# Channel attention over depthwise-convolved features, then a gated mixture of experts

A Trainium2 kernel in raw Bass, and a series of changes to it. Each change is traced through the code, then its result is given.

The kernel takes sixteen images as eight pairs through a software pipeline of turns -1 to 9, with turns 3 to 6 in a device loop. Turn `i` normalises pair `i + 1`, convolves pair `i`, attends in pair `i - 1`, and runs the gate and first expert layer for the pairs before that. TensorE works from high and low parts of the data into eight PSUM banks, ScalarE copies and applies activations, VectorE does statistics, depthwise taps and gating, and GpSimd does powers and low parts. A tail transposes the gate coefficients, spreads them over the hidden rows in `bank[0]` to `bank[2]`, and finishes the second expert layer. Counted semaphores order all engines and DMAs, with banks reused under release counts such as `hid_free`, `qk_taken` and `rk_taken`.

## The inputs

The reference program's inputs, by name, type and shape:

~~~text
x: float32 [16, 96, 16, 16]
L0_conv_w_qkv: float32 [288, 96]
L0_conv_w_dw: float32 [288, 1, 3, 3]
L0_conv_w_proj: float32 [96, 96]
L0_conv_temperature: float32 [1, 8, 1, 1]
L1_conv_gate_w: float32 [96, 4]
L1_conv_gate_b: float32 [4]
L1_conv_w1: float32 [4, 96, 96]
L1_conv_b1: float32 [4, 96]
L1_conv_w2: float32 [4, 96, 96]
L1_conv_b2: float32 [4, 96]
~~~

## The kernel

This version passes the check below. Parts that the changes do not touch are left out, as marked.

~~~python
from contextlib import ExitStack
import concourse.bass as bass
from concourse import mybir
ALU = mybir.AluOpType
ACT = mybir.ActivationFunctionType
AX = mybir.AxisListType
F32 = mybir.dt.float32
F16 = mybir.dt.float16
BF16 = mybir.dt.bfloat16
B, C, H, W = 16, 96, 16, 16
HW = H * W
PAIRS = B // 2
T = 2 * HW
TILES = T // 128
TAPS = 9
HEADS = 8
D = C // HEADS
GROUP = C // 32
EXPERTS = 4
ED = EXPERTS * C
MT = ED // 128
QK = 2 * C
GN_EPS = 1e-5
L2_EPS = 1e-12
X_SCALE = 16.0
W_SCALE = 16.0
TINY = 1e-20
URANK = 6
U = 2 * URANK
VP = W + 1
VROWS = 2 * H + 1
PLAIN = 3
PACKS = 6
CONSTS = [("ident", 128), ("avg", C), ("dev", C), ("head", C), ("slot", D), ("tri", 16),
          ("sel", 2), ("part", 3)]
CONST_AT = {}
# ... lines 37 to 40 left out
CONST_W = _at
def build(nc, x, w_qkv, w_dw, w_proj, temperature, gate_w, gate_b, w1, b1, w2, b2, consts, out):
    ctx = ExitStack()
    with ctx:
        def sb(name, shape, dt=F32):
            return ctx.enter_context(nc.sbuf_tensor(name, shape, dt))
        def sem(name):
            return ctx.enter_context(nc.semaphore(name))
        cst = sb("cst", [128, CONST_W])
        def const(name, parts):
            a, b = CONST_AT[name]
            return cst[0:parts, a:b]
# ... lines 53 to 127 left out
        hidden = sb("hidden", [128, PAIRS, MT, T])
        logits = sb("logits", [128, PAIRS, TILES, EXPERTS])
        NT = PAIRS * TILES
        EARLY = (PAIRS - 2) * TILES
# ... lines 132 to 160 left out
        spread = sb("spread", [U, ED], BF16)
        bias_hi = sb("bias_hi", [U, C], BF16)
        bias_rest = sb("bias_rest", [U, C])
        bias_mid = sb("bias_mid", [U, C], BF16)
        bias_lo = sb("bias_lo", [U, C], BF16)
        bias32 = sb("bias32", [U, C])
        bias_a = sb("bias_a", [U, C])
        bias_b = sb("bias_b", [U, C])
        bias_c = sb("bias_c", [U, C])
        bias_d = sb("bias_d", [U, C])
        bias_u = sb("bias_u", [U, C], BF16)
        h_mixed = [sb(f"h_mixed{p}", [128, MT, T]) for p in range(2)]
        out_sb = [sb(f"out_sb{p}", [C, T]) for p in range(2)]
        bank = [ctx.enter_context(nc.psum_tensor(f"bank{n}", [128, 512], F32)) for n in range(8)]
        qk_ps = bank[0:2]
        v_ps = bank[2]
        sc_ps = bank[3]
        small_ps = bank[4]
        out_ps = bank[5]
        hid_ps = [bank[2], bank[6], bank[7]]
        y_ps = bank[6:8]
        uT_bank = [sc_ps, out_ps, sc_ps, sc_ps]
        MEAN, DEVI, VAR, MIX, LOGIT = 0, 4, 8, 16, 16 + QK
        SQ, RK = QK, QK + 4
        in_w = sem("in_w")
        in_dw = sem("in_dw")
        in_late = sem("in_late")
        in_x = [sem(f"in_x{i}") for i in range(3)]
        in_rest = sem("in_rest")
        ones_set = sem("ones_set")
        pads_set = sem("pads_set")
        prep = sem("prep")
        passed = sem("passed")
        wT_ready = sem("wT_ready")
        wc_full = sem("wc_full")
        wc_hi_set = sem("wc_hi_set")
        wc_lo_set = sem("wc_lo_set")
        wv_set = sem("wv_set")
        floors_set = sem("floors_set")
        in_c = sem("in_c")
        temp_ready = sem("temp_ready")
        late_T = sem("late_T")
        late_set = sem("late_set")
# ... lines 204 to 210 left out
        eps_ready = sem("eps_ready")
        rstd_ready = sem("rstd_ready")
        norm_done = sem("norm_done")
        xs_ready = sem("xs_ready")
        hi_mid = sem("hi_mid")
        hi_ready = sem("hi_ready")
        lo_mid = sem("lo_mid")
        lo_ready = sem("lo_ready")
        packed = [sem(f"packed{p}") for p in range(2)]
        w_packed = sem("w_packed")
        w1_step = sem("w1_step")
# ... lines 222 to 225 left out
        tile_done = sem("tile_done")
        qk_taken = sem("qk_taken")
        gram_done = sem("gram_done")
        gram_taken = sem("gram_taken")
# ... lines 230 to 273 left out
        def wait(eng, s, value):
            if not isinstance(value, int) or value > 0:
                eng.wait_ge(s, value)
        def wait_apart(eng, s, value):
            wait(eng, s, value)
            if not isinstance(value, int):
                eng.sem_inc(passed, 1)
        def i_is(i, value):
            return isinstance(i, int) and i == value
        def last_heads(i):
            return i_is(i, PAIRS)
        def chunk(c):
            return slice(0, EARLY) if c == 0 else slice(EARLY, NT)
        def pair_packed(pair, parity):
            return 8 * PACKS * (pair - parity) + 16 * PACKS
        def inner(t, dx):
            return t[0:C, dx, :, 1:H + 1, :]
        def window(t, half, dy):
            r = 8 * half + dy
            return t[:, r:r + 8, :].rearrange("c h w -> c (h w)")
        def turns(eng, turn):
            def short(i):
                turn(i, i % 2, i + 1 < PAIRS, 0 <= i < PAIRS, 0 <= i - 1 < PAIRS, 0 <= i - 2 < PAIRS,
                     0 <= i - 3 < PAIRS - 1)
            for i in range(-1, 3):
                short(i)
            with eng.Fori(1, 3) as k:
                turn(2 * k + 1, 1, True, True, True, True, True)
                turn(2 * k + 2, 0, True, True, True, True, True)
            for i in range(7, PAIRS + 2):
                short(i)
        def v_window(dy, dx):
            at = (1 + dy) * VP + 1 + dx
            return v_grid[:, at:at + VROWS * VP].rearrange("c (r w) -> c r w", w=VP)[:, :, 0:W]
        block = ctx.enter_context(nc.Block())
        @block.sync
        def _(eng):
            def load(i, landed):
                eng.dma_start(x_sb[:, i, :].rearrange("c (b t) -> c b t", b=2), x_dram[i]).then_inc(landed, 16)
            def pack(i, par):
                wait_apart(eng, hi_ready, i + 1)
                wait_apart(eng, tile_done, 4 * (i - 1))
                eng.dma_start(x_b[par][0:C], x_a[par][0:C]).then_inc(packed[par], 16)
                wait_apart(eng, lo_ready, i + 1)
                eng.dma_start(x_a[par][C:128], x_lo[par][0:32]).then_inc(packed[par], 16)
                eng.dma_start(x_b[par][C:128], x_lo[par][32:64]).then_inc(packed[par], 16)
                for dx in range(3):
                    eng.dma_start(x_c[par][32 * dx:32 * dx + 32], x_lo[par][64:C, dx]).then_inc(packed[par], 16)
            load(0, in_x[0])
            eng.dma_start(wqkv_sb[:, :, :], w_qkv.rearrange("(s o) c -> o s c", s=3)).then_inc(in_w, 16)
            eng.dma_start(wdw_sb[:, :, :], w_dw.rearrange("(s o) a b c -> o s (a b c)", s=3)).then_inc(in_w, 16)
            eng.dma_start(wdw_all[:, :], w_dw[0:QK].rearrange("o a b c -> (o a b c)").unsqueeze(0)
                          .broadcast_to([C, QK * TAPS])).then_inc(in_dw, 16)
            load(1, in_x[1])
            load(2, in_x[2])
            for dst, src in ((wproj_sb[:, :], w_proj), (gate_w_sb[:, :], gate_w),
                             (w1_sb[:, :, :], w1.rearrange("e d c -> (e d) c")
                              .rearrange("(m p) c -> p m c", p=128)),
                             (w2_sb[:, :].rearrange("p (e d) -> p e d", e=EXPERTS), w2.rearrange("e o d -> o e d")),
                             (b2_sb[:, :], b2),
                             (gate_b_sb[:, :], gate_b.unsqueeze(0).broadcast_to([128, EXPERTS])),
                             (temp_all[:, :], temperature.rearrange("a h b c -> a (h b c)").broadcast_to([C, HEADS]))):
                eng.dma_start(dst, src).then_inc(in_late, 16)
            eng.dma_start(b1_sb[:, :], b1.rearrange("e d -> (e d)").rearrange("(m p) -> p m", p=128),
                          allow_slow_non_contiguous=True).then_inc(in_late, 16)
            pack(0, 0)
            eng.wait_ge(wc_hi_set, 3)
            eng.dma_start(w_a[C:128, :, :], w_a[0:32, :, :]).then_inc(w_packed, 16)
            eng.dma_start(w_b[C:128, :, :], w_a[32:64, :, :]).then_inc(w_packed, 16)
            for dx in range(3):
                eng.dma_start(w_c[32 * dx:32 * dx + 32, :, :],
                              w_a[64:C, :, :].rearrange("c (y x) o -> c y x o", y=3)[:, :, dx, :]).then_inc(w_packed, 16)
            for i in range(3, PAIRS):
                load(i, in_rest)
            pack(1, 1)
            with eng.Fori(1, PAIRS // 2) as k:
                for p in range(2):
                    pack(2 * k + p, p)
            with eng.Fori(0, PAIRS // 2) as k:
                for p in range(2):
                    i = 2 * k + p
                    eng.wait_ge(y_taken, i + 1)
                    eng.dma_start(out_dram[i], out_sb[p][:, :].rearrange("c (b t) -> c b t", b=2))\
                       .then_inc(stored[p], 16)
            for p in range(2):
                eng.wait_ge(stored[p], 16 * PAIRS // 2)
        @block.scalar
        def _(eng):
            eng.dma_start(cst[:, :], consts).then_inc(in_c, 16)
            eng.sem_inc(hid_free, 3)
            def copy_late():
                eng.wait_ge(late_T, 1)
                eng.copy(wprojT[:, :], out_ps[0:C, 0:C])
                eng.copy(w1_hi[:, :, :], hid_ps[1][0:C, 0:ED].rearrange("p (m d) -> p m d", m=MT))
                eng.copy(w2T[:, :, :], hid_ps[2][:, 0:MT * C].rearrange("p (m d) -> p m d", m=MT))\
                   .then_inc(late_set, 1)
            def high_weights(lo, hi):
                for g in range(lo, hi):
                    eng.wait_ge(wc_full, g + 1)
                    eng.copy(w_a[0:C, 3 * g:3 * g + 3, :], wc[:, 3 * g:3 * g + 3, :]).then_inc(wc_hi_set, 1)
                    if g == 0:
                        eng.copy(wv_hi[:, :], v_ps[0:C, 0:C]).then_inc(wv_set, 1)
            def take_v(i):
                eng.wait_ge(v_ready, i + 1)
                wait(eng, tap_done, 8 * i)
                if isinstance(i, int) and i == 0:
                    eng.wait_ge(pads_set, 1)
                grid = v_grid[:, VP:VP + 2 * (H + 1) * VP].rearrange(
                    "c (b h w) -> c b h w", b=2, w=VP)[:, :, 0:H, 1:W + 1]
                eng.copy(grid, v_ps[0:C, :].rearrange("c (b h w) -> c b h w", b=2, w=W)).then_inc(v_taken, 1)
            def centre_tap(i, par):
                eng.wait_ge(v_taken, i + 1)
                wait(eng, out_done, i - 1)
                if isinstance(i, int) and i == 0:
                    eng.wait_ge(prep, 6)
                eng.activation(v_acc[par][:, :, :], v_window(0, 0), ACT.Copy, scale=v_taps[:, 4:5])\
                   .then_inc(v_init, 1)
            def take_qk(i, b):
                eng.wait_ge(tile_done, TILES * i + 2 * b + 2)
                wait(eng, gram_done, i)
                src = qk_ps[b][:, 0:2 * QK].rearrange("p (t o) -> p t o", t=2)
                eng.copy(qk_sb[:, 2 * b:2 * b + 2, :], src)
                eng.activation(qk_sq[:, 2 * b:2 * b + 2, :], src, ACT.Square).then_inc(qk_taken, 1)
            def relu(m, lo, hi):
                for n in range(lo, hi):
                    eng.wait_ge(hid_done, MT * m + n + 1)
                    eng.activation(hidden[:, m, n, :], hid_ps[n][:, :], ACT.Relu,
                                   bias=b1_sb[:, n:n + 1], scale=w1_back[:, n:n + 1]).then_inc(hid_free, 1)
            def gate_exps(c):
                eng.wait_ge(g_in_ready, c + 1)
                eng.activation(g_exp[:, chunk(c), :], g_in[:, chunk(c), :], ACT.Exp).then_inc(g_exp_ready, 1)
            def top_exps(c):
                eng.wait_ge(top_diff_ready, c + 1)
                eng.activation(top_exp[:, chunk(c)], top_diff[:, chunk(c)], ACT.Exp).then_inc(top_exp_ready, 1)
            def turn(i, par, nxt, conv, att, moe, hid):
                q = 1 - par
                eng.wait_ge(mean_ready, i + 2)
# ... lines 411 to 417 left out
                if nxt:
                    eng.wait_ge(norm_done, i + 2)
                    wait(eng, lo_mid, i)
                    for b in range(2):
                        a = eng.activation(xs[q][:, b * HW:(b + 1) * HW], x_sb[:, i + 1, b * HW:(b + 1) * HW],
                                           ACT.Identity, scale=rstd[:, b:b + 1], bias=shift[:, b:b + 1])
                    a.then_inc(xs_ready, 1)
                    eng.wait_ge(xs_ready, i + 2)
                    wait(eng, tile_done, 4 * i)
                    if isinstance(i, int) and i <= 0:
                        eng.wait_ge(pads_set, i + 2)
                    src = xs[q][:, :].rearrange("c (b h w) -> c b h w", b=2, w=W)
                    eng.copy(inner(x_a[q], 1), src).then_inc(hi_mid, 1)
                    if isinstance(i, int) and i == -1:
                        high_weights(0, 1)
                    eng.copy(inner(x_a[q], 0)[:, :, :, 1:W], src[:, :, :, 0:W - 1])
                    eng.copy(inner(x_a[q], 2)[:, :, :, 0:W - 1], src[:, :, :, 1:W]).then_inc(hi_ready, 1)
                if att:
                    eng.wait_ge(sc_ready, i)
                    eng.activation(sc_exp[:, :, :], sc_in[:, :, :], ACT.Exp).then_inc(exp_ready, 1)
                if isinstance(i, int) and i == -1:
                    high_weights(1, 3)
                elif nxt:
                    eng.wait_ge(lo_mid, i + 2)
                    src = inner(x_lo[q], 1)
                    eng.copy(inner(x_lo[q], 0)[:, :, :, 1:W], src[:, :, :, 0:W - 1])
                    eng.copy(inner(x_lo[q], 2)[:, :, :, 0:W - 1], src[:, :, :, 1:W]).then_inc(lo_ready, 1)
                if conv:
                    take_qk(i, 0)
                def xn2_half(b):
                    return eng.activation(xn2[par][:, b * HW:(b + 1) * HW], x_sb[:, i - 2, b * HW:(b + 1) * HW],
                                          ACT.Identity, scale=rstd[:, 2 + b:3 + b], bias=shift[:, 2 + b:3 + b])
                if moe:
                    eng.wait_ge(norm_done, i + 2)
# ... lines 452 to 455 left out
                    wait(eng, out_done, i - 1)
                    eng.copy(mix_sb[:, :, :], small_ps[0:C, MIX:MIX + QK].rearrange("p (b o) -> p b o", b=2))\
                       .then_inc(mix_ready, 1)
                if moe:
                    xn2_half(1).then_inc(xn2_ready, 1)
                    eng.wait_ge(xn2_ready, i - 1)
                    eng.copy(xn2_hi[par][:, :], xn2[par][:, :]).then_inc(xn2_hi_ready, 1)
                if conv:
                    take_qk(i, 1)
                if isinstance(i, int) and i == 0:
                    copy_late()
                if i_is(i, PAIRS + 1):
                    top_exps(0)
                if hid and not last_heads(i):
                    relu(i - 3, 0, MT)
            turns(eng, turn)
            def take_u(n):
                eng.wait_ge(uT_done, n + 1)
                eng.copy(u_sb[:, n * 1024:(n + 1) * 1024],
                         uT_bank[n][0:U, :].bitcast(BF16)[:, 0:1024]).then_inc(u_taken, 1)
            gate_exps(1)
            take_u(0)
            take_u(1)
            relu(PAIRS - 1, 0, MT)
            eng.wait_ge(bias_done, 1)
            eng.copy(bias32[:, :], out_ps[0:U, 0:C]).then_inc(bias_copied, 1)
            take_u(2)
            top_exps(1)
            take_u(3)
        @block.gpsimd
        def _(eng):
            eng.memset(mv[:, :, :], 1.0)
            eng.memset(minus_half[:, :], -0.5).then_inc(ones_set, 1)
            eng.memset(x_sb[:, PAIRS, :], 0.0).then_inc(ones_set, 1)
            for p in range(2):
                for t in (x_a[p], x_lo[p]):
                    for row in (0, H + 1):
                        eng.memset(t[0:C, :, :, row, :], 0.0)
                    eng.memset(inner(t, 0)[:, :, :, 0:1], 0.0)
                    z = eng.memset(inner(t, 2)[:, :, :, W - 1:W], 0.0)
                if p == 0:
                    z = eng.memset(v_grid[:, :], 0.0)
                z.then_inc(pads_set, 1)
            eng.memset(ones[:, :], 1.0).then_inc(ones_set, 1)
            def low_parts(i, q):
                wait_apart(eng, hi_mid, i + 2)
                wait_apart(eng, tile_done, 4 * i)
                eng.tensor_tensor(inner(x_lo[q], 1), xs[q][:, :].rearrange("c (b h w) -> c b h w", b=2, w=W),
                                  inner(x_a[q], 1), ALU.subtract).then_inc(lo_mid, 1)
            def head_rnorm(i):
                eng.wait_ge(norm2_ready, i)
                eng.tensor_tensor(rnorm[:, :], norm2[:, :], minus_half[:, :], ALU.pow).then_inc(rnorm_ready, 1)
            def turn(i, par, nxt, conv, att, moe, hid):
                q = 1 - par
                if att:
                    sq = qk_sq[:, :, :].rearrange("p (b h) o -> p b h o", b=2)
                    wait_apart(eng, qk_taken, 2 * i)
                    eng.tensor_tensor(sq_sum[:, :, :], sq[:, :, 0, :], sq[:, :, 1, :], ALU.add).then_inc(sq_ready, 1)
                if last_heads(i):
                    head_rnorm(i)
                eng.wait_ge(eps_ready, i + 2)
                eng.tensor_tensor(rstd[:, :], var_eps[:, :], minus_half[:, :], ALU.pow).then_inc(rstd_ready, 1)
                if att and not last_heads(i):
                    head_rnorm(i)
                if nxt:
                    low_parts(i, q)
                if moe:
                    wait_apart(eng, xn2_hi_ready, i - 1)
                    eng.tensor_tensor(xn2_lo[par][:, :], xn2[par][:, :], xn2_hi[par][:, :], ALU.subtract)\
                       .then_inc(xn2_lo_ready, 1)
            turns(eng, turn)
            steps = [0]
            def step(ins):
                steps[0] += 1
                ins.then_inc(bias_step, 1)
                eng.wait_ge(bias_step, steps[0])
            def part(k):
                return const("part", U)[:, k:k + 1].broadcast_to([U, C])
            eng.wait_ge(bias_copied, 1)
            step(eng.tensor_copy(bias_hi[:, :], bias32[:, :]))
            step(eng.tensor_tensor(bias_rest[:, :], bias32[:, :], bias_hi[:, :], ALU.subtract))
            step(eng.tensor_copy(bias_mid[:, :], bias_rest[:, :]))
            step(eng.tensor_tensor(bias_lo[:, :], bias_rest[:, :], bias_mid[:, :], ALU.subtract))
            eng.tensor_tensor(bias_a[:, :], bias_hi[:, :], part(0), ALU.mult)
            eng.tensor_tensor(bias_b[:, :], bias_mid[:, :], part(1), ALU.mult)
            step(eng.tensor_tensor(bias_c[:, :], bias_lo[:, :], part(2), ALU.mult))
            step(eng.tensor_tensor(bias_d[:, :], bias_a[:, :], bias_b[:, :], ALU.add))
            eng.tensor_tensor(bias_u[:, :], bias_d[:, :], bias_c[:, :], ALU.add).then_inc(bias_ready, 1)
        @block.tensor
        def _(eng):
            def prepare_qkv():
                eng.wait_ge(prep, 5)
                for s in range(3):
                    to = sc_ps[0:C, s * C:(s + 1) * C] if s < 2 else v_ps[0:C, 0:C]
                    mm = eng.transpose(to, wqkv_scaled[:, s, :], const("ident", C)[:, 0:C])
                mm.then_inc(wT_ready, 1)
            def prepare_late():
                eng.wait_ge(w1_step, 4)
                eng.transpose(out_ps[0:C, 0:C], wproj_sb[:, :], const("ident", C)[:, 0:C])
                for m in range(MT):
                    eng.transpose(hid_ps[1][0:C, m * 128:(m + 1) * 128], w1_scaled[:, m, :], const("ident", 128))
                    mm = eng.transpose(hid_ps[2][:, m * C:(m + 1) * C], w2_sb[:, m * 128:(m + 1) * 128],
                                       const("ident", C)[:, 0:C])
                mm.then_inc(late_T, 1)
            def conv_taps(i, par, n, first, last):
                b, half = n // 2, n % 2
                if half == 0 and first == 0:
                    wait(eng, qk_taken, 2 * i + b - 1)
                ps = qk_ps[b][:, half * QK:(half + 1) * QK]
                if isinstance(i, int) and i == 0 and n < PLAIN:
                    if n == 0 and first == 0:
                        eng.wait_ge(lo_ready, 1)
                    for t in range(first, last):
                        dy, dx = t // 3, t % 3
                        if n == 0 and dx == 0:
                            eng.wait_ge(wc_hi_set, dy + 1)
                            eng.wait_ge(wc_lo_set, dy + 1)
                        hi, lo = (window(x[par][0:C, dx, b], half, dy) for x in (x_a, x_lo))
                        eng.matmul(ps, hi, w_a[0:C, t, :], start=(t == 0), stop=False, skip_group_check=True)
                        eng.matmul(ps, hi, w_b[0:C, t, :], start=False, stop=False, skip_group_check=True)
                        mm = eng.matmul(ps, lo, w_a[0:C, t, :], start=False, stop=(t == TAPS - 1),
                                        skip_group_check=True)
                else:
                    if first == 0 and isinstance(i, int) and i == 0 and n == PLAIN:
                        eng.wait_ge(w_packed, 16 * 5)
                        eng.wait_ge(packed[par], pair_packed(i, par))
                    elif first == 0 and n == 0:
                        eng.wait_ge(packed[par], pair_packed(i, par))
                    for t in range(first, last):
                        dy, dx = t // 3, t % 3
                        eng.matmul(ps, window(x_a[par][:, dx, b], half, dy), w_a[:, t, :], start=(t == 0), stop=False,
                                   skip_group_check=True)
                        mm = eng.matmul(ps, window(x_b[par][:, dx, b], half, dy), w_b[:, t, :], start=False,
                                        stop=False, skip_group_check=True)
                        if dx == 2:
                            mm = eng.matmul(ps, window(x_c[par][:, b], half, dy), w_c[:, dy, :], start=False,
                                            stop=(t == TAPS - 1), skip_group_check=True)
                if last == TAPS:
                    mm.then_inc(tile_done, 1)
            def norm_means(i):
                eng.wait_ge(mv_ready, i + 2)
                wait(eng, norm_done, i + 1)
                wait(eng, logit_free, i - 1)
                if isinstance(i, int) and i == -1:
                    eng.wait_ge(in_c, 16)
                eng.matmul(small_ps[0:C, MEAN:MEAN + 4], const("avg", C), mv[:, :, 0], start=True, stop=True)
                eng.matmul(small_ps[0:C, DEVI:DEVI + 4], const("dev", C), mv[:, :, 0], start=True, stop=True)\
                   .then_inc(mean_ready, 1)
            def norm_vars(i):
                eng.wait_ge(vd_ready, i + 2)
                eng.matmul(small_ps[0:C, VAR:VAR + 4], const("avg", C), var_dev[:, :], start=True, stop=True)\
                   .then_inc(var_ready, 1)
            def project_v(i, par):
                eng.wait_ge(hi_ready, i + 1)
                eng.wait_ge(lo_mid, i + 1)
                wait(eng, v_taken, i)
                wait(eng, hid_free, MT * (i - 4) + 4)
                if isinstance(i, int) and i == 0:
                    eng.wait_ge(wv_set, 2)
                for n, (wt, xt) in enumerate(((wv_hi, x_a), (wv_lo, x_a), (wv_hi, x_lo))):
                    mm = eng.matmul(v_ps[0:C, :], wt[:, :], inner(xt[par], 1), start=(n == 0), stop=(n == 2))
                mm.then_inc(v_ready, 1)
            def gram(i):
                eng.wait_ge(qk_taken, 2 * i)
                wait(eng, rk_taken, i - 1)
                for b in range(2):
                    for h in range(2):
                        eng.matmul(sc_ps[0:C, b * C:(b + 1) * C], qk_sb[:, 2 * b + h, 0:C],
                                   qk_sb[:, 2 * b + h, C:QK], start=(h == 0), stop=(h == 1))
            def norms(i):
                eng.wait_ge(sq_ready, i)
                if isinstance(i, int) and i == 1:
                    eng.wait_ge(ones_set, 3)
                for b in range(2):
                    for kind in range(2):
                        at = SQ + 2 * kind + b
                        mm = eng.matmul(sc_ps[0:C, at:at + 1], sq_sum[:, b, kind * C:(kind + 1) * C],
                                        ones[:, 0:1], start=True, stop=True)
                mm.then_inc(gram_done, 1)
            def spread_rk(i):
                eng.wait_ge(diag_ready, i)
                eng.matmul(sc_ps[0:C, RK:RK + 2 * D], const("head", C), k_diag[:, :, :].rearrange("p b e -> p (b e)"),
                           start=True, stop=True).then_inc(rk_done, 1)
            def mix_heads(i):
                eng.wait_ge(attn_ready, i)
                eng.wait_ge(norm_done, i + 2)
                if isinstance(i, int) and i == 1:
                    eng.wait_ge(late_set, 1)
                for b in range(2):
                    mm = eng.matmul(small_ps[0:C, MIX + b * C:MIX + (b + 1) * C], attn[:, b, :], wprojT[:, :],
                                    start=True, stop=True)
                mm.then_inc(mix_done, 1)
            def apply_mix(i, par):
                eng.wait_ge(mix_ready, i)
                eng.wait_ge(tap_done, 8 * i)
                wait(eng, x1_done, i - 1)
                for b in range(2):
                    mm = eng.matmul(out_ps[0:C, b * HW:(b + 1) * HW], mix_sb[:, b, :],
                                    v_acc[1 - par][:, b * (H + 1):b * (H + 1) + H, :].rearrange("c h w -> c (h w)"),
                                    start=True, stop=True)
                mm.then_inc(out_done, 1)
            def gate(i, par, att):
                eng.wait_ge(xn2_ready, i - 1)
                if att:
                    eng.wait_ge(mix_ready, i)
                else:
                    eng.wait_ge(norm_done, i + 2)
                for t in range(TILES):
                    mm = eng.matmul(small_ps[:, LOGIT + 4 * t:LOGIT + 4 * t + 4], xn2[par][:, t * 128:(t + 1) * 128],
                                    gate_w_sb[:, :], start=True, stop=True)
                mm.then_inc(gate_done, 1)
            def first(m, par, lo, hi, v_count):
                for n in range(lo, hi):
                    eng.wait_ge(hid_free, MT * m + n + 1)
                    if n == 0:
                        if isinstance(m, int) and m == 0:
                            eng.wait_ge(w1_step, 5)
                        wait(eng, v_taken, v_count)
                        eng.wait_ge(xn2_lo_ready, m + 1)
                    ps = hid_ps[n][:, :]
                    eng.matmul(ps, w1_hi[:, n, :], xn2_hi[par][:, :], start=True, stop=False)
                    eng.matmul(ps, w1_lo[:, n, :], xn2_hi[par][:, :], start=False, stop=False)
                    eng.matmul(ps, w1_hi[:, n, :], xn2_lo[par][:, :], start=False, stop=True).then_inc(hid_done, 1)
            def turn(i, par, nxt, conv, att, moe, hid):
                if conv:
                    project_v(i, par)
                if att:
                    gram(i)
                if isinstance(i, int) and i == 0:
                    conv_taps(i, par, 0, 0, 3)
                norm_means(i)
                if conv and not (isinstance(i, int) and i == 0):
                    conv_taps(i, par, 0, 0, 3)
                if att:
                    norms(i)
                norm_vars(i)
                if conv:
                    conv_taps(i, par, 0, 3, TAPS)
                    conv_taps(i, par, 1, 0, TAPS)
                    conv_taps(i, par, 2, 0, 3)
                if last_heads(i):
                    first(i - 3, 1 - par, 0, 2, PAIRS)
                if att:
                    spread_rk(i)
                if last_heads(i):
                    first(i - 3, 1 - par, 2, MT, 0)
                if conv:
                    conv_taps(i, par, 2, 3, TAPS)
                    conv_taps(i, par, 3, 0, TAPS)
                if isinstance(i, int) and i == -1:
                    prepare_qkv()
                if isinstance(i, int) and i == 0:
                    prepare_late()
                if hid and not last_heads(i):
                    first(i - 3, 1 - par, 0, 2, i + 1 if conv else PAIRS)
                if att:
                    mix_heads(i)
                if hid and not last_heads(i):
                    first(i - 3, 1 - par, 2, MT, 0)
                if att:
                    apply_mix(i, par)
                if moe:
                    gate(i, par, att)
            turns(eng, turn)
            def turn_u(n):
                for s in range(8):
                    mm = eng.transpose(uT_bank[n][0:U, :].bitcast(BF16)[:, s * 128:(s + 1) * 128],
                                       u_tok[:, 8 * n + s, :], ident_bf[:, :])
                mm.then_inc(uT_done, 1)
            eng.wait_ge(u_ready, 1)
            eng.wait_ge(rk_taken, PAIRS)
            eng.wait_ge(x1_done, PAIRS)
            turn_u(0)
            turn_u(1)
            first(PAIRS - 1, 1, 0, 2, PAIRS)
            eng.wait_ge(present_ready, 1)
            eng.wait_ge(logit_free, PAIRS + 1)
            both = present[:, 2, :, :]
            eng.matmul(small_ps[0:U, 0:2 * EXPERTS], ones[:, 0:U], both.rearrange("p r e -> p (r e)"),
                       start=True, stop=True)
            for r in range(2):
                mm = eng.matmul(small_ps[0:EXPERTS, 16 + r * URANK:16 + (r + 1) * URANK], both[:, r, :],
                                ones[:, 0:URANK], start=True, stop=True)
            mm.then_inc(count_done, 1)
            first(PAIRS - 1, 1, 2, MT, 0)
            eng.wait_ge(on_cols_ready, 1)
            eng.wait_ge(u_taken, 2)
            eng.matmul(out_ps[0:U, 0:C], on_cols[:, :], b2_sb[:, :], start=True, stop=True).then_inc(bias_done, 1)
            def coefs(i):
                for m in range(MT):
                    wait_apart(eng, mixed_done, MT * i + m - MT + 1)
                    eng.matmul(bank[m][:, :], spread[:, m * 128:(m + 1) * 128], u_sb[:, bass.ts(i, T)],
                               start=True, stop=True).then_inc(coef_done, 1)
            def second(i, par):
                wait_apart(eng, y_taken, i - 1)
                ps = y_ps[par][0:C, :]
                for m in range(MT):
                    eng.wait_ge(mixed_done, MT * i + m + 1)
                    eng.matmul(ps, w2T[:, m, :], h_mixed[par][:, m, :], start=(m == 0), stop=False)
                if i_is(i, 0):
                    eng.wait_ge(bias_ready, 1)
                eng.matmul(ps, bias_u[:, :], u_sb[:, bass.ts(i, T)], start=False, stop=True).then_inc(y_done, 1)
            eng.wait_ge(spread_ready, 1)
            eng.wait_ge(qk_taken, 2 * PAIRS)
            eng.wait_ge(hid_free, MT * PAIRS + 3)
            coefs(0)
            turn_u(2)
            coefs(1)
            second(0, 0)
            eng.wait_ge(u_taken, 3)
            coefs(2)
            second(1, 1)
            eng.wait_ge(u_ready, 2)
            turn_u(3)
            eng.wait_ge(u_taken, 4)
            with eng.Fori(1, PAIRS // 2 - 1) as k:
                coefs(2 * k + 1)
                second(2 * k, 0)
                coefs(2 * k + 2)
                second(2 * k + 1, 1)
            coefs(PAIRS - 1)
            second(PAIRS - 2, 0)
            second(PAIRS - 1, 1)
        @block.vector
        def _(eng):
            eng.sem_inc(logit_free, 1)
            def prep_scales():
                eng.wait_ge(in_w, 32)
                eng.tensor_reduce(max_w[:, :], wqkv_sb[:, :, :], AX.X, ALU.max, apply_absolute_value=True)
                eng.tensor_reduce(max_dw[:, :], wdw_sb[:, :, :], AX.X, ALU.max, apply_absolute_value=True)\
                   .then_inc(prep, 1)
                eng.wait_ge(prep, 1)
# ... lines 788 to 794 left out
            def scale_weights():
                eng.wait_ge(prep, 4)
                eng.tensor_tensor(wqkv_scaled[:, :, :], wqkv_sb[:, :, :],
                                  row_scale[:, :].unsqueeze(2).broadcast_to([C, 3, C]), ALU.mult).then_inc(prep, 1)
                eng.tensor_scalar(v_taps[:, :], wdw_sb[:, 2, :], row_max[:, 2:3], 1.0 / X_SCALE,
                                  ALU.mult, ALU.mult).then_inc(prep, 1)
            def combine_weights():
                eng.wait_ge(wT_ready, 1)
                eng.wait_ge(in_dw, 16)
                for g in range(3):
                    taps = wdw_all[:, :].rearrange("p (o t) -> p t o", t=TAPS)[:, 3 * g:3 * g + 3, :]
                    eng.tensor_tensor(wc[:, 3 * g:3 * g + 3, :], taps,
                                      sc_ps[0:C, 0:QK].unsqueeze(1).broadcast_to([C, 3, QK]), ALU.mult)\
                       .then_inc(wc_full, 1)
            def low_weights(q):
                for g in range(3):
# ... lines 811 to 813 left out
                    if g == 0:
# ... lines 815 to 819 left out
                        eng.tensor_copy(inner(x_lo[q], 0)[:, :, :, 1:W], src[:, :, :, 0:W - 1])
                        eng.tensor_copy(inner(x_lo[q], 2)[:, :, :, 0:W - 1], src[:, :, :, 1:W]).then_inc(lo_ready, 1)
            def prep_w1():
                eng.wait_ge(in_late, 16 * 8)
# ... lines 824 to 849 left out
            def x_stats(j):
                for b in range(2):
                    s = eng.bn_stats(stats[:, b, :], x_sb[:, j, b * HW:(b + 1) * HW])
                s.then_inc(x_stats_done, 1)
            def x1_stats(j):
                wait_apart(eng, x1_done, j + 1)
                for b in range(2):
                    s = eng.bn_stats(stats[:, 2 + b, :], x_sb[:, j, b * HW:(b + 1) * HW])
                s.then_inc(x1_stats_done, 1)
            def channel_means(i, nxt, moe):
                if nxt:
                    wait_apart(eng, x_stats_done, i + 2)
                if moe:
                    wait_apart(eng, x1_stats_done, i - 1)
                for b in ((0, 1) if nxt else ()) + ((2, 3) if moe else ()):
                    s = eng.bn_aggr(mv[:, b, :], stats[:, b, :])
                s.then_inc(mv_ready, 1)
            steps = [0]
            def step(ins):
                steps[0] += 1
                ins.then_inc(g_step, 1)
                eng.wait_ge(g_step, steps[0])
            def gate_logits(c):
                t = chunk(c)
                flat = logits[:, :, :, :].rearrange("p i t e -> p (i t) e")[:, t, :]
                eng.wait_ge(logit_free, PAIRS - 1 if c == 0 else PAIRS + 1)
                step(eng.tensor_reduce(g_max[:, t], flat, AX.X, ALU.max))
                eng.tensor_tensor(g_in[:, t, :], flat, g_max[:, t].unsqueeze(2).broadcast_to(list(flat.shape)),
                                  ALU.subtract).then_inc(g_in_ready, 1)
# ... lines 879 to 914 left out
            def gate_weights(c):
# ... lines 916 to 929 left out
                s.then_inc(u_ready, 1)
            def turn(i, par, nxt, conv, att, moe, hid):
                q = 1 - par
                a, m = i - 1, i - 2
# ... lines 934 to 964 left out
                if conv:
                    taps(i, par, 0, 1)
                eng.wait_ge(rstd_ready, i + 2)
                eng.scalar_tensor_tensor(out=shift[:, :], in0=small_ps[0:C, MEAN:MEAN + 4], scalar=-1.0,
                                         in1=rstd[:, :], op0=ALU.mult, op1=ALU.mult).then_inc(norm_done, 1)
                if isinstance(i, int) and i == -1:
                    scale_weights()
# ... lines 972 to 1031 left out
                if att:
                    eng.wait_ge(out_done, i)
                    eng.tensor_tensor(x_sb[:, a, :], x_sb[:, a, :], out_ps[0:C, :], ALU.add).then_inc(x1_done, 1)
                    x1_stats(a)
                if moe:
# ... lines 1037 to 1046 left out
            SM = 8
            OUTER = [(dy, dx) for dy in (-1, 0, 1) for dx in (-1, 0, 1) if (dy, dx) != (0, 0)]
            def taps(i, par, lo, hi):
                if lo == 0:
                    eng.wait_ge(v_init, i + 1)
                for n in range(lo, hi):
                    dy, dx = OUTER[n]
                    t = 3 * (dy + 1) + dx + 1
                    wait(eng, tap_done, 8 * i + n)
                    eng.scalar_tensor_tensor(out=v_acc[par][:, :, :], in0=v_window(dy, dx), scalar=v_taps[:, t:t + 1],
                                             in1=v_acc[par][:, :, :], op0=ALU.mult, op1=ALU.add).then_inc(tap_done, 1)
# ... lines 1058 to 1075 left out
            def mix(i, par):
                wait(eng, y_done, i - 1)
                for m in range(MT):
                    eng.wait_ge(coef_done, MT * i + m + 1)
                    eng.tensor_tensor(h_mixed[par][:, m, :], hidden[:, i, m, :], bank[m][:, :], ALU.mult)\
                       .then_inc(mixed_done, 1)
            def add(i, par):
                eng.wait_ge(y_done, i + 1)
                wait(eng, stored[par], 8 * (i - par))
                eng.tensor_tensor(out_sb[par][:, :], x_sb[:, i, :], y_ps[par][0:C, :], ALU.add)\
                   .then_inc(y_taken, 1)
# ... lines 1087 to 1119 left out
_INS = ["x", "L0_conv_w_qkv", "L0_conv_w_dw", "L0_conv_w_proj", "L0_conv_temperature", "L1_conv_gate_w",
        "L1_conv_gate_b", "L1_conv_w1", "L1_conv_b1", "L1_conv_w2", "L1_conv_b2"]
def kernel(**inputs):
# ... lines 1123 to 1128 left out
    for name, a in named:
        arrays[f"in_{name}"] = a
        args.append(nc.dram_tensor(f"in_{name}", a.shape, mybir.dt.from_np(a.dtype), kind="ExternalInput").ap())
    out = nc.dram_tensor("out_0", (B, C, H, W), F32, kind="ExternalOutput").ap()
# ... lines 1133 to 1136 left out
~~~

## The check

Each version is built for the chip and then run in the instruction-level simulator with its race detector on. The run must end, and the outputs must be finite and agree with the reference within bounds. A version can fail by a data race (a PSUM bank conflict among them), a semaphore race, a deadlock, NaN or inf, wrong values, a read of memory that it has not written, or a refusal by the build. The simulator fills memory that was never written with NaN and refuses most reads of bytes that still belong to an earlier tile.

## Change 1, to the kernel above

This one passes the check and is taken as given; some later changes start from it.

~~~diff
--- before.py
+++ after.py
@@ -479,8 +479,8 @@
             relu(PAIRS - 1, 0, MT)
             eng.wait_ge(bias_done, 1)
             eng.copy(bias32[:, :], out_ps[0:U, 0:C]).then_inc(bias_copied, 1)
+            top_exps(1)
             take_u(2)
-            top_exps(1)
             take_u(3)
         @block.gpsimd
         def _(eng):
@@ -514,7 +514,9 @@
                 if last_heads(i):
                     head_rnorm(i)
                 eng.wait_ge(eps_ready, i + 2)
-                eng.tensor_tensor(rstd[:, :], var_eps[:, :], minus_half[:, :], ALU.pow).then_inc(rstd_ready, 1)
+                used = slice(0 if conv or nxt else 2, 4)
+                eng.tensor_tensor(rstd[:, used], var_eps[:, used], minus_half[:, used], ALU.pow)\
+                   .then_inc(rstd_ready, 1)
                 if att and not last_heads(i):
                     head_rnorm(i)
                 if nxt:
@@ -562,12 +564,14 @@
                 if half == 0 and first == 0:
                     wait(eng, qk_taken, 2 * i + b - 1)
                 ps = qk_ps[b][:, half * QK:(half + 1) * QK]
-                if isinstance(i, int) and i == 0 and n < PLAIN:
+                if i_is(i, 0) or i_is(i, 1) and n == 0:
                     if n == 0 and first == 0:
-                        eng.wait_ge(lo_ready, 1)
+                        eng.wait_ge(lo_ready, i + 1)
+                    if n == TILES - 1 and first == 0:
+                        eng.wait_ge(packed[par], pair_packed(i, par))
                     for t in range(first, last):
                         dy, dx = t // 3, t % 3
-                        if n == 0 and dx == 0:
+                        if i_is(i, 0) and n == 0 and dx == 0:
                             eng.wait_ge(wc_hi_set, dy + 1)
                             eng.wait_ge(wc_lo_set, dy + 1)
                         hi, lo = (window(x[par][0:C, dx, b], half, dy) for x in (x_a, x_lo))
@@ -576,10 +580,9 @@
                         mm = eng.matmul(ps, lo, w_a[0:C, t, :], start=False, stop=(t == TAPS - 1),
                                         skip_group_check=True)
                 else:
-                    if first == 0 and isinstance(i, int) and i == 0 and n == PLAIN:
+                    if first == 0 and i_is(i, 1) and n == 1:
                         eng.wait_ge(w_packed, 16 * 5)
-                        eng.wait_ge(packed[par], pair_packed(i, par))
-                    elif first == 0 and n == 0:
+                    if first == 0 and n == (1 if i_is(i, 1) else 0):
                         eng.wait_ge(packed[par], pair_packed(i, par))
                     for t in range(first, last):
                         dy, dx = t // 3, t % 3
@@ -592,6 +595,9 @@
                                             stop=(t == TAPS - 1), skip_group_check=True)
                 if last == TAPS:
                     mm.then_inc(tile_done, 1)
+            def keep_warm(n, ps=qk_ps[1]):
+                for _ in range(n):
+                    eng.matmul(ps[:, 0:128], ones[:, :], ones[:, :], start=True, stop=True)
             def norm_means(i):
                 eng.wait_ge(mv_ready, i + 2)
                 wait(eng, norm_done, i + 1)
~~~

## Change 2, on top of change 1

~~~diff
--- before.py
+++ after.py
@@ -474,6 +474,7 @@
                 eng.copy(u_sb[:, n * 1024:(n + 1) * 1024],
                          uT_bank[n][0:U, :].bitcast(BF16)[:, 0:1024]).then_inc(u_taken, 1)
             gate_exps(1)
+            relu(PAIRS - 2, 2, MT)
             take_u(0)
             take_u(1)
             relu(PAIRS - 1, 0, MT)
@@ -514,7 +515,7 @@
                 if last_heads(i):
                     head_rnorm(i)
                 eng.wait_ge(eps_ready, i + 2)
-                used = slice(0 if conv or nxt else 2, 4)
+                used = slice(0, 2) if i_is(i, -1) else slice(0 if conv else 2, 4)
                 eng.tensor_tensor(rstd[:, used], var_eps[:, used], minus_half[:, used], ALU.pow)\
                    .then_inc(rstd_ready, 1)
                 if att and not last_heads(i):
@@ -595,9 +596,6 @@
                                             stop=(t == TAPS - 1), skip_group_check=True)
                 if last == TAPS:
                     mm.then_inc(tile_done, 1)
-            def keep_warm(n, ps=qk_ps[1]):
-                for _ in range(n):
-                    eng.matmul(ps[:, 0:128], ones[:, :], ones[:, :], start=True, stop=True)
             def norm_means(i):
                 eng.wait_ge(mv_ready, i + 2)
                 wait(eng, norm_done, i + 1)
~~~

The change adds `relu(PAIRS - 2, 2, MT)` after `gate_exps(1)`, limits the `rstd` power to columns 0 and 1 in the first turn, and deletes `keep_warm`. Two things are to be checked: whether every `rstd` column read for `shift` in that turn has been written, and whether the added `relu` keeps the `hid_free` count matched to the releases of `hid_ps`.

`turns` begins with `for i in range(-1, 3):`, so turn -1 issues the first power. There `i_is(i, -1)` holds, `used` is `slice(0, 2)`, and GpSimd writes columns 0 and 1 of `rstd`, then raises `rstd_ready` to 1. VectorE passes `eng.wait_ge(rstd_ready, i + 2)` at 1 and forms `shift` with `in1=rstd[:, :]`, all four columns. Columns 2 and 3 get their first power in turn 0, where `conv` gives `slice(0, 4)`. The `shift` operation therefore reads two unwritten columns and is refused. In the printed lines the values so formed go unused: `xn2_half` uses those columns of `shift` from turn 2, after they have been formed again.

The added `relu` is a second fault. Turn 9 already runs `relu(i - 3, 0, MT)` for pair 6. With the initial 3 and three releases for pairs 0 to 6, `hid_free` is 24, exactly what `first(PAIRS - 1, 1, 2, MT, 0)` awaits. The extra call reads `hid_ps[2]` once more after that release and adds a surplus 25th. It sits in the tail, so turn -1 is met first.

Verdict: it reads memory that it has not written, or goes out of bounds.

Result: the version read memory that it had not written, or went out of bounds.

~~~text
RuntimeError: Attempt to read data for sbuf tensor rstd (id: 50) accessed memory that's partially uninitialized
~~~

## Change 3, on top of change 1

~~~diff
--- before.py
+++ after.py
@@ -485,6 +485,7 @@
         @block.gpsimd
         def _(eng):
             eng.memset(mv[:, :, :], 1.0)
+            eng.memset(rstd[:, :], 1.0)
             eng.memset(minus_half[:, :], -0.5).then_inc(ones_set, 1)
             eng.memset(x_sb[:, PAIRS, :], 0.0).then_inc(ones_set, 1)
             for p in range(2):
@@ -514,7 +515,7 @@
                 if last_heads(i):
                     head_rnorm(i)
                 eng.wait_ge(eps_ready, i + 2)
-                used = slice(0 if conv or nxt else 2, 4)
+                used = slice(0, 2) if i_is(i, -1) else slice(0 if conv else 2, 4)
                 eng.tensor_tensor(rstd[:, used], var_eps[:, used], minus_half[:, used], ALU.pow)\
                    .then_inc(rstd_ready, 1)
                 if att and not last_heads(i):
@@ -595,9 +596,6 @@
                                             stop=(t == TAPS - 1), skip_group_check=True)
                 if last == TAPS:
                     mm.then_inc(tile_done, 1)
-            def keep_warm(n, ps=qk_ps[1]):
-                for _ in range(n):
-                    eng.matmul(ps[:, 0:128], ones[:, :], ones[:, :], start=True, stop=True)
             def norm_means(i):
                 eng.wait_ge(mv_ready, i + 2)
                 wait(eng, norm_done, i + 1)
~~~

The change fills `rstd` with 1.0 at the start, limits its power to columns 0 and 1 in the first turn, and deletes the uncalled `keep_warm`. Two things are to be checked: whether all four `rstd` columns hold finished writes when `shift` is formed in that turn, and whether each turn's power covers every column that `xs` and `xn2_half` then use.

`eng.memset(rstd[:, :], 1.0)` is second on the GpSimd queue and covers four columns. The power of turn -1 follows on that queue, rewrites columns 0 and 1, and raises `rstd_ready` to 1. The Trainium skill's GPSIMD page says that a core starts its share of the next instruction after finishing its share of the current one, and that completion needs all eight cores with their writes landed. Both instructions address the same partitions, so `rstd_ready` at 1 covers the memset too. VectorE waits for that 1 before reading `in1=rstd[:, :]`, and finds four written columns.

`xs` reads columns 0 and 1 under `nxt`, turns -1 to 6. The power covers `slice(0, 2)` in turn -1 and `slice(0, 4)` in turns 0 to 7. In the device loop `i` is no integer, `i_is` is false and `conv` is True, giving `slice(0, 4)`. `xn2_half` reads columns 2 and 3 under `moe`, turns 2 to 9; turns 8 and 9 use `slice(2, 4)`. Columns 0 and 1 then keep turn 7's values, so `shift` stays defined. `keep_warm` had no caller.

Verdict: it passes the check.

Result: the version passed the check.

## Change 4, to the kernel above

~~~diff
--- before.py
+++ after.py
@@ -179,7 +179,7 @@
         out_ps = bank[5]
         hid_ps = [bank[2], bank[6], bank[7]]
         y_ps = bank[6:8]
-        uT_bank = [sc_ps, out_ps, sc_ps, sc_ps]
+        uT_bank = [bank[0], bank[1], bank[3], bank[3]]
         MEAN, DEVI, VAR, MIX, LOGIT = 0, 4, 8, 16, 16 + QK
         SQ, RK = QK, QK + 4
         in_w = sem("in_w")
@@ -475,10 +475,10 @@
                          uT_bank[n][0:U, :].bitcast(BF16)[:, 0:1024]).then_inc(u_taken, 1)
             gate_exps(1)
             take_u(0)
-            take_u(1)
             relu(PAIRS - 1, 0, MT)
             eng.wait_ge(bias_done, 1)
             eng.copy(bias32[:, :], out_ps[0:U, 0:C]).then_inc(bias_copied, 1)
+            take_u(1)
             take_u(2)
             top_exps(1)
             take_u(3)
@@ -724,9 +724,9 @@
                 mm.then_inc(uT_done, 1)
             eng.wait_ge(u_ready, 1)
             eng.wait_ge(rk_taken, PAIRS)
-            eng.wait_ge(x1_done, PAIRS)
-            turn_u(0)
-            turn_u(1)
+            eng.wait_ge(qk_taken, 2 * PAIRS)
+            for n in range(3):
+                turn_u(n)
             first(PAIRS - 1, 1, 0, 2, PAIRS)
             eng.wait_ge(present_ready, 1)
             eng.wait_ge(logit_free, PAIRS + 1)
@@ -739,7 +739,7 @@
             mm.then_inc(count_done, 1)
             first(PAIRS - 1, 1, 2, MT, 0)
             eng.wait_ge(on_cols_ready, 1)
-            eng.wait_ge(u_taken, 2)
+            eng.wait_ge(x1_done, PAIRS)
             eng.matmul(out_ps[0:U, 0:C], on_cols[:, :], b2_sb[:, :], start=True, stop=True).then_inc(bias_done, 1)
             def coefs(i):
                 for m in range(MT):
@@ -756,10 +756,10 @@
                     eng.wait_ge(bias_ready, 1)
                 eng.matmul(ps, bias_u[:, :], u_sb[:, bass.ts(i, T)], start=False, stop=True).then_inc(y_done, 1)
             eng.wait_ge(spread_ready, 1)
-            eng.wait_ge(qk_taken, 2 * PAIRS)
+            eng.wait_ge(u_taken, 1)
             eng.wait_ge(hid_free, MT * PAIRS + 3)
             coefs(0)
-            turn_u(2)
+            eng.wait_ge(u_taken, 2)
             coefs(1)
             second(0, 0)
             eng.wait_ge(u_taken, 3)
~~~

The change puts the `u_tok` transposes in `bank[0]`, `bank[1]` and `bank[3]`, issues the first three together, and moves `take_u(1)` behind the `bias32` copy, with the waits rearranged. Two things are to be checked: whether `bank[3]` is free and its part of `u_tok` ready when `turn_u(2)` runs, and whether `take_u(1)` has read `bank[1]` before `coefs(0)` writes it.

`turn_u(2)` reads `u_tok` slots 16 to 23. `EARLY` is 6 * 4 = 24, so these belong to chunk 0, which `eng.wait_ge(u_ready, 1)` covers. `bank[3]` is `sc_ps`, which `gram` itself reuses on `rk_taken`; `eng.wait_ge(rk_taken, PAIRS)` stands before the transposes. The first place holds.

`turn_u(1)` fills `bank[1]`. ScalarE now runs `take_u(0)`, the three `relu` steps, the `bias32` copy, and only then `take_u(1)`. In front of `coefs(0)` TensorE waits for `spread_ready` 1, `u_taken` 1 and `hid_free` 3 * 8 + 3 = 27. The `u_taken` count of 1 comes from `take_u(0)`, and 27 comes from the last `relu`; both precede `take_u(1)` on ScalarE. The new `eng.wait_ge(u_taken, 2)` stands behind `coefs(0)`.

Inside `coefs(0)` the `mixed_done` values are -2, -1 and 0, so `wait` emits nothing. At m = 1 the matmul writes `bank[1]`, partitions 0 to 127, while `take_u(1)` may still be reading partitions 0 to 11. That is one bank and one quadrant with two unordered engines, a data race.

Verdict: it fails with a data race.

Result: the version failed with a data race.

~~~text
PsumBankConflict: PSUM bank conflict (core 0): PE WRITE(bank1) and the earlier Activation READ(bank1) both use PSUM bank 1, partitions 0-31, and nothing orders them: the earlier instruction is Activation instruction #191 and engine PE is only synchronized with Activation instructions through #189. Two engines may not access one 2048-byte PSUM bank within the same 32-partition quadrant at the same time, reads included and whether or not their bytes overlap (here partitions 0-11 on Activation and 0-127 on PE): the bank is one single-ported RAM per partition and the hardware does not arbitrate. On trn2 the NEFF runs to completion and NRT reports TRAINIUM_NC_ERROR_TYPE_PSUM_COLLISION (NRT_EXEC_COMPLETED_WITH_ERR, code 1004), a colliding read can return corrupted data and a colliding Activation or DVE write is mostly dropped; measured for every pairing of a PE write, an Activation read or write and a DVE read or write in one block, clean across quadrants and across banks. Order the two with a semaphore wait, or put them on different banks. (neuron-cc's scheduler fences such pairs, in a pass concourse does not run; Tile serializes the accesses to each PSUM bank.)
[cut]
~~~

## Change 5, to the kernel above

~~~diff
--- before.py
+++ after.py
@@ -179,7 +179,7 @@
         out_ps = bank[5]
         hid_ps = [bank[2], bank[6], bank[7]]
         y_ps = bank[6:8]
-        uT_bank = [sc_ps, out_ps, sc_ps, sc_ps]
+        uT_bank = [bank[0], bank[1], bank[3], bank[3]]
         MEAN, DEVI, VAR, MIX, LOGIT = 0, 4, 8, 16, 16 + QK
         SQ, RK = QK, QK + 4
         in_w = sem("in_w")
~~~

The change makes `uT_bank` name `bank[0]`, `bank[1]`, `bank[3]` and `bank[3]`, leaving every instruction and wait in its place. Two things are to be checked: whether `take_qk` has finished reading both `qk_ps` banks before `turn_u(0)` and `turn_u(1)` write them, and whether `take_u(0)` and `take_u(1)` have emptied those banks before `coefs(0)` writes them.

`take_qk(i, 0)` and `take_qk(i, 1)` run for pairs 0 to 7 and raise `qk_taken` sixteen times. Each increment sits on the Square, behind the copy of the same `src` on ScalarE, whose queue the Trainium skill's PSUM page gives as strict FIFO. In turn 8 TensorE issues `gram(8)`, whose `eng.wait_ge(qk_taken, 2 * i)` is a wait for 16. `turn_u(0)` and `turn_u(1)` come later on the TensorE queue, as does everything after `turns(eng, turn)`. Both `qk_ps` banks have been read out by then.

Each `turn_u` writes 8 * 128 two-byte values per partition, 2048 bytes, one bank. `take_u(0)` and `take_u(1)` wait for `uT_done` 1 and 2, and each adds one to `u_taken`. TensorE stops at `eng.wait_ge(u_taken, 2)` before the bias matmul, and `coefs(0)` with its writes to `bank[0]` to `bank[2]` follows that matmul. Both copies have finished by then. `turn_u(2)` and `turn_u(3)` keep their bank, because `sc_ps` is `bank[3]`, and no semaphore count moves.

Verdict: it passes the check.

Result: the version passed the check.
